# Moving the value-head transpose and its high/low split to the front of the attention slot, with the transpose bank's waits re-counted

A Trainium2 kernel in raw Bass, reviewed for correctness before it was run.

## The reference

~~~python
import numpy as np
import jax
import jax.numpy as jnp
def _softmax(x, axis=-1):
    return jax.nn.softmax(x, axis=axis)
def _gelu(x):
    return jax.nn.gelu(x, approximate=True)
def _silu(x):
    return jax.nn.silu(x)
def _sigmoid(x):
    return jax.nn.sigmoid(x)
def _layernorm(x, axis=-1, eps=1e-05):
    m = jnp.mean(x, axis=axis, keepdims=True)
    v = jnp.var(x, axis=axis, keepdims=True)
    return (x - m) / jnp.sqrt(v + eps)
def _scatter_add(tgt, idx, src, axis=0):
    return tgt.at[idx].add(src)
def _segment_sum(src, seg, n):
    return jax.ops.segment_sum(src, seg, n)
kernel_name = 'mk_decoder_postln_d1_seqx_r4_4fc5f6'
def setup_inputs(seed: int=0):
    np.random.seed(seed)
    _w = jnp.asarray
    def _rec_inputs():
        import jax
        import jax.numpy as jnp
        _rk = jax.random.key(seed)
        x = -0.000125 + 0.9999 * jax.random.normal(jax.random.fold_in(_rk, 1), (2, 512, 1024), jnp.float32)
        _lenS = 512 - jax.random.randint(jax.random.fold_in(_rk, 7), (2,), 0, max(1, 512 // 4) + 1, jnp.int32)
        _lenS2 = 1024 - jax.random.randint(jax.random.fold_in(_rk, 8), (2,), 0, max(1, 1024 // 4) + 1, jnp.int32)
        _ctx_4096P = jax.random.normal(jax.random.fold_in(_rk, 11), (2, 16, 1024), jnp.float32)
        _ctx_4096c = jax.random.dirichlet(jax.random.fold_in(_rk, 511), 0.3 * jnp.ones((16,), jnp.float32), (2, 1024))
        _ctx_4096t = jnp.einsum('bsk,bkd->bsd', _ctx_4096c, _ctx_4096P)
        _ctx_4096t = _ctx_4096t * jax.lax.rsqrt(jnp.mean(jnp.square(_ctx_4096t)) + 1e-12) * 0.953939
        ctx_4096 = -5.72187e-05 + 0.999849 * (_ctx_4096t + 0.3 * jax.random.normal(jax.random.fold_in(_rk, 611), (2, 1024, 1024), jnp.float32))
        return (x, ctx_4096)
    x, ctx_4096 = _rec_inputs()
    def _L0_attn_setup():
        import jax, jax.numpy as jnp
        import numpy as np
        D_MODEL = 1024
        N_Q = 32
        N_KV = 8
        HD = 128
        SLIDE = 128
        def _gqa_swa_attention(q, k, v, slide):
            B, Hq, N, D = q.shape
            Hkv = k.shape[1]
            G = Hq // Hkv
            qg = q.reshape(B, Hkv, G, N, D)
            scale = 1.0 / jnp.sqrt(jnp.asarray(D, q.dtype))
            s = jnp.einsum('bhgnd,bhmd->bhgnm', qg, k) * scale
            i = jnp.arange(N)[:, None]
            j = jnp.arange(N)[None, :]
            mask = j <= i
            if slide > 0:
                mask = mask & (i - j < slide)
            s = jnp.where(mask[None, None, None], s, jnp.asarray(-jnp.inf, s.dtype))
            p = jax.nn.softmax(s, axis=-1)
            o = jnp.einsum('bhgnm,bhmd->bhgnd', p, v)
            return o.reshape(B, Hq, N, D)
        key = jax.random.key(seed)
        ks = jax.random.split(key, 5)
        std = 0.01
        x = jax.random.normal(ks[0], (2, 512, D_MODEL), dtype=jnp.float32)
        wq = jax.random.normal(ks[1], (N_Q * HD, D_MODEL), dtype=jnp.float32) * std
        wk = jax.random.normal(ks[2], (N_KV * HD, D_MODEL), dtype=jnp.float32) * std
        wv = jax.random.normal(ks[3], (N_KV * HD, D_MODEL), dtype=jnp.float32) * std
        wo = jax.random.normal(ks[4], (D_MODEL, N_Q * HD), dtype=jnp.float32) * std
        return {'x': x, 'wq': wq, 'wk': wk, 'wv': wv, 'wo': wo}
    _L0_attn_all = _L0_attn_setup()
    _L0_attn_in = {k: v for k, v in _L0_attn_all.items() if k in ('wq', 'wk', 'wv', 'wo')}
    del _L0_attn_all
    def _L0_xattn_setup():
        import jax, jax.numpy as jnp
        import numpy as np
        QMIN = 0.0
        QMAX = 255.0
        def fake_quant(x, scale, zp):
            s = scale.reshape(())
            z = zp.reshape(())
            q = jnp.clip(jnp.round(x / s + z), QMIN, QMAX)
            return (q - z) * s
        key = jax.random.key(seed)
        k1, k2 = jax.random.split(key)
        B, M, K, N = (4, 512, 1024, 1024)
        x1 = jax.random.normal(k1, (B, M, K), dtype=jnp.float32)
        x2 = jax.random.normal(k2, (B, K, N), dtype=jnp.float32)
        x1_scale = jnp.full((1,), 8.0 / 255.0, dtype=jnp.float32)
        x1_zp = jnp.full((1,), 128.0, dtype=jnp.float32)
        x2_scale = jnp.full((1,), 8.0 / 255.0, dtype=jnp.float32)
        x2_zp = jnp.full((1,), 128.0, dtype=jnp.float32)
        return {'x1': x1, 'x2': x2, 'x1_scale': x1_scale, 'x1_zp': x1_zp, 'x2_scale': x2_scale, 'x2_zp': x2_zp}
    _L0_xattn_all = _L0_xattn_setup()
    _L0_xattn_in = {k: v for k, v in _L0_xattn_all.items() if k in ('x1_scale', 'x1_zp', 'x2_scale', 'x2_zp')}
    del _L0_xattn_all
    def _L0_ffn_setup():
        import jax, jax.numpy as jnp
        import numpy as np
        HIDDEN = 1024
        INTER = 2752
        def _ternary_quantize(w):
            scale = jnp.mean(jnp.abs(w))
            return jnp.clip(jnp.round(w / scale), -1.0, 1.0) * scale
        key = jax.random.key(seed)
        kx, kg, ku, kd = jax.random.split(key, 4)
        x = jax.random.normal(kx, (2, 512, HIDDEN), dtype=jnp.float32)
        w_gate = _ternary_quantize(jax.random.normal(kg, (INTER, HIDDEN), dtype=jnp.float32) * 0.02)
        w_up = _ternary_quantize(jax.random.normal(ku, (INTER, HIDDEN), dtype=jnp.float32) * 0.02)
        w_down = _ternary_quantize(jax.random.normal(kd, (HIDDEN, INTER), dtype=jnp.float32) * 0.02)
        return {'x': x, 'w_gate': w_gate, 'w_up': w_up, 'w_down': w_down}
    _L0_ffn_all = _L0_ffn_setup()
    _L0_ffn_in = {k: v for k, v in _L0_ffn_all.items() if k in ('w_gate', 'w_up', 'w_down')}
    del _L0_ffn_all
    return {'x': x, 'ctx_4096': ctx_4096, 'L0_attn_wq': _L0_attn_in['wq'], 'L0_attn_wk': _L0_attn_in['wk'], 'L0_attn_wv': _L0_attn_in['wv'], 'L0_attn_wo': _L0_attn_in['wo'], 'L0_xattn_x1_scale': _L0_xattn_in['x1_scale'], 'L0_xattn_x1_zp': _L0_xattn_in['x1_zp'], 'L0_xattn_x2_scale': _L0_xattn_in['x2_scale'], 'L0_xattn_x2_zp': _L0_xattn_in['x2_zp'], 'L0_ffn_w_gate': _L0_ffn_in['w_gate'], 'L0_ffn_w_up': _L0_ffn_in['w_up'], 'L0_ffn_w_down': _L0_ffn_in['w_down']}
def reference(x, ctx_4096, L0_attn_wq, L0_attn_wk, L0_attn_wv, L0_attn_wo, L0_xattn_x1_scale, L0_xattn_x1_zp, L0_xattn_x2_scale, L0_xattn_x2_zp, L0_ffn_w_gate, L0_ffn_w_up, L0_ffn_w_down):
    import jax
    import jax.numpy as jnp
    def _L0_attn_ref(x, wq, wk, wv, wo):
        import jax, jax.numpy as jnp
        import numpy as np
        D_MODEL = 1024
        N_Q = 32
        N_KV = 8
        HD = 128
        SLIDE = 128
        def _gqa_swa_attention(q, k, v, slide):
            B, Hq, N, D = q.shape
            Hkv = k.shape[1]
            G = Hq // Hkv
            qg = q.reshape(B, Hkv, G, N, D)
            scale = 1.0 / jnp.sqrt(jnp.asarray(D, q.dtype))
            s = jnp.einsum('bhgnd,bhmd->bhgnm', qg, k) * scale
            i = jnp.arange(N)[:, None]
            j = jnp.arange(N)[None, :]
            mask = j <= i
            if slide > 0:
                mask = mask & (i - j < slide)
            s = jnp.where(mask[None, None, None], s, jnp.asarray(-jnp.inf, s.dtype))
            p = jax.nn.softmax(s, axis=-1)
            o = jnp.einsum('bhgnm,bhmd->bhgnd', p, v)
            return o.reshape(B, Hq, N, D)
        B, N, _ = x.shape
        q = (x @ wq.T).reshape(B, N, N_Q, HD).transpose(0, 2, 1, 3)
        k = (x @ wk.T).reshape(B, N, N_KV, HD).transpose(0, 2, 1, 3)
        v = (x @ wv.T).reshape(B, N, N_KV, HD).transpose(0, 2, 1, 3)
        o = _gqa_swa_attention(q, k, v, SLIDE)
        o = o.transpose(0, 2, 1, 3).reshape(B, N, N_Q * HD)
        return o @ wo.T
    def _L0_xattn_ref(x1, x2, x1_scale, x1_zp, x2_scale, x2_zp):
        import jax, jax.numpy as jnp
        import numpy as np
        QMIN = 0.0
        QMAX = 255.0
        def fake_quant(x, scale, zp):
            s = scale.reshape(())
            z = zp.reshape(())
            q = jnp.clip(jnp.round(x / s + z), QMIN, QMAX)
            return (q - z) * s
        q1 = fake_quant(x1, x1_scale, x1_zp)
        q2 = fake_quant(x2, x2_scale, x2_zp)
        return jnp.matmul(q1, q2)
    def _L0_ffn_ref(x, w_gate, w_up, w_down):
        import jax, jax.numpy as jnp
        import numpy as np
        HIDDEN = 1024
        INTER = 2752
        def _ternary_quantize(w):
            scale = jnp.mean(jnp.abs(w))
            return jnp.clip(jnp.round(w / scale), -1.0, 1.0) * scale
        xf = x.astype(jnp.float32) / 128.0
        gate = jnp.einsum('bsh,ih->bsi', xf, w_gate)
        up = jnp.einsum('bsh,ih->bsi', xf, w_up)
        inter = jax.nn.silu(gate) * up
        inter_q = jnp.trunc(jnp.clip(inter * 128.0, -128.0, 127.0)).astype(jnp.int8)
        down = jnp.einsum('bsi,hi->bsh', inter_q.astype(jnp.float32), w_down)
        out = jnp.trunc(jnp.clip(down * 128.0, -128.0, 127.0)).astype(jnp.int8)
        return out
    x = _layernorm(x + _L0_attn_ref(x, L0_attn_wq, L0_attn_wk, L0_attn_wv, L0_attn_wo), axis=-1)
    x = _layernorm(x + _L0_xattn_ref(x, ctx_4096, L0_xattn_x1_scale, L0_xattn_x1_zp, L0_xattn_x2_scale, L0_xattn_x2_zp), axis=-1)
    x = _layernorm(x + _L0_ffn_ref(x, L0_ffn_w_gate, L0_ffn_w_up, L0_ffn_w_down), axis=-1)
    return x
_drawn_inputs = setup_inputs
def setup_inputs(seed=0):
    import zlib
    import numpy as np
    out = dict(_drawn_inputs(seed))
    spreads = {}
    factors = {'L0_attn_wq': 7.401, 'L0_attn_wk': 7.241}
    for name, (base, spread) in spreads.items():
        noise = np.random.default_rng([zlib.crc32(name.encode()), seed]).standard_normal(out[name].shape)
        drawn = base * np.exp(spread * noise) if base else spread * noise
        out[name] = jnp.asarray(drawn.astype(out[name].dtype))
    for name, factor in factors.items():
        out[name] = (out[name] * factor).astype(out[name].dtype)
    return out
~~~

## The kernel before

This version passed the check below.

Parts that the change does not touch are left out, as marked.

~~~python
from contextlib import ExitStack
import concourse.bass as bass
from concourse import mybir
F32 = mybir.dt.float32
F32R = mybir.dt.float32r
BF16 = mybir.dt.bfloat16
U32 = mybir.dt.uint32
U8 = mybir.dt.uint8
I32 = mybir.dt.int32
ALU = mybir.AluOpType
ACT = mybir.ActivationFunctionType
AX_X = mybir.AxisListType.X
P = 128
BATCH, SEQ, DM = 2, 512, 1024
TOK = BATCH * SEQ
TILES = TOK // P
TPB = SEQ // P
DC = DM // P
HQ, HKV, HD = 32, 8, 128
GROUP = HQ // HKV
UNITS = GROUP * BATCH
KCTX = 1024
KC = KCTX // P
FFN = 2752
FC = -(-FFN // P)
REST = FFN - (FC - 1) * P
SAMPLE = 256
HALF = 512
NH = DM // HALF
SCALE = float(HD) ** -0.5
EPS = 1e-5
MASKED = -3.0e38
ROUND = 12582912.0
QMAX = 255.0
LOW_BY_POOL = 6
CENTRE = 128.0
PA11, PS2, PA12, PS3, PS1, PA22, PS4 = range(7)
PRODUCTS = (PA11, PS2, PA12, PS3, PS1, PA22, PS4)
FIRST_ORDER = (PA11, PS1, PA12, PS2, PS3, PA22, PS4)
OPENS = (PA11, PS2, PS1, PA22)
QUADS = (HQ + 2 * HKV) // 2
KH = DC // 2
SLOT_PRODUCTS = ((0, 1, 2), (3, 4), (5, 6, 7), (8, 9), (10, 11), (12, 13))
PLAIN_BLOCKS = (PA11, PS1, PA12, PA22)
HEADS_FROM = 2
UNITS_FROM = HQ // 2 + HEADS_FROM
EARLY_STEPS = (2, 5), (1, 4), (0, 3, 6), (2, 4, 6)
EARLY_GU, EARLY_D = 2, 8
EARLY = EARLY_GU + EARLY_D
U_TILES = 3 * FC
def wait(engine, semaphore, count):
    if not isinstance(count, int) or count > 0:
        engine.wait_ge(semaphore, count)
def build(nc, x_rows, x_cols, w_att, ctx_rows, x1_scale, x1_zp, x2_scale, x2_zp, w_gu, w_down, out):
    with ExitStack() as stack:
        def sem(name):
            return stack.enter_context(nc.semaphore(name))
# ... lines 58 to 135 left out
        sample = place("sample", [P, 3, SAMPLE], F32, at_k + 34816)
        ctx_q = place("ctx_q", [P, BATCH * KC, KCTX], BF16, at_r4)
        ctx_raw = place("ctx_raw", [P, 2, KCTX], F32, at_r4 + 32768)
        at_t = xo_at[PS3]
# ... lines 140 to 146 left out
        x2_whole = place("x2_whole", [P, DC, P], F32, at_t + 20480)
        ctx_sum = place("ctx_sum", [P, BATCH, DM], F32, at_r4 + 32768)
        x_qt = place("x_qt", [P, 2, DC, P], BF16, at_r4 + 40960)
        at_x = xo_at[PA11]
# ... lines 151 to 177 left out
        ps = stack.enter_context(nc.psum_tensor("ps", [P, 8, HALF], F32))
# ... lines 179 to 221 left out
        v_high = sem("v_high")
        v_low = sem("v_low")
        scores_done = sem("scores_done")
        cur_copied = sem("cur_copied")
# ... lines 226 to 232 left out
        p_high = sem("p_high")
        p_low = sem("p_low")
        p_masked = sem("p_masked")
        pv_done = sem("pv_done")
# ... lines 237 to 312 left out
        k_rows = nc.dram_tensor("k_rows", (HKV, BATCH, P, SEQ), F32).ap()
        v_rows = nc.dram_tensor("v_rows", (HKV, BATCH, P, SEQ), F32).ap()
        q_rows = nc.dram_tensor("q_rows", (HKV, GROUP, BATCH, P, SEQ), F32).ap()
        wo_high = nc.dram_tensor("wo_high", (HKV + 1, GROUP, P, DM), F32).ap()
        wo_low = nc.dram_tensor("wo_low", (HKV + 1, GROUP, P, DM), F32).ap()
# ... lines 318 to 329 left out
        BLOCKS = (PA11, PA12, PS3, PS2, PS1, PA22, PS4)
# ... lines 331 to 354 left out
        X_ORDER = (X11, X12, X21, X22, PS1 + 10, PS2 + 10, PS3 + 10, PA22 + 10)
# ... lines 356 to 364 left out
        def x_arrived(engine, block, c):
            if block == X11:
                engine.wait_ge(x_part[block][c], 16)
            elif block == X12:
                engine.wait_ge(x_part[block][c // 2], 32)
            else:
# ... lines 371 to 390 left out
        def out_block(j, k, last):
            if j < 6:
                return -1, int(j >= 2), (2 * (j % 2) + k, 4 + 2 * (j % 2) + k)[j >= 2], int(j < 2 or j >= 4)
            if last:
                return 0, 0, k, j - 6
# ... lines 396 to 398 left out
        OUT_BLOCKS = HKV * 2 * TILES
        TILE_ADDED = [OUT_BLOCKS - 13, OUT_BLOCKS - 12] + [OUT_BLOCKS - 14 + 2 * t for t in range(2, TILES)]
        S1, Z1, S2, Z2, R1, R2, S12, NZ2S, NZ1S, KNZ2, SIZE_G, SIZE_U, SIZE_D, INV_G, INV_U, INV_D, SIZE_G128, SIZE_D128, TOP, TOP128, UNROUND = range(21)
        u_gu = nc.dram_tensor("u_gu", (FC + 10, 2, P, DM), F32).ap()
        u_dn = nc.dram_tensor("u_dn", (FC + 3, P, DM), BF16).ap()
# ... lines 404 to 418 left out
        def early_tile(n, k):
            if n < UNITS_FROM or n >= UNITS_FROM + len(EARLY_STEPS) or k not in EARLY_STEPS[n - UNITS_FROM]:
                return None
            before = EARLY_STEPS[:n - UNITS_FROM]
# ... lines 423 to 425 left out
        CONSTS = 10
        DN_TURNS = (FC - 6) // 4
        assert FC % 4 == 2 and DN_TURNS == TPB
        PAIRS = FC // 2
        def unit_of(m, by_batch):
            return (m % 2, m // 2) if by_batch else (m // 2, m % 2)
        U_STEPS = 3
        U_BANK = [6, 4, 0, 2]
# ... lines 434 to 442 left out
        def _(sp):
# ... lines 444 to 478 left out
            def load_key(g, b):
                wait(sp, k_low, g * BATCH + b)
                sp.dma_start(k_raw[:, :], k_rows[g if b < BATCH else g + 1, b % BATCH]).then_inc(k_loaded, 16)
            def load_value(g, b):
                wait(sp, vt_done, g * BATCH + b)
                sp.dma_start(v_raw[:, :], v_rows[g if b < BATCH else g + 1, b % BATCH]).then_inc(v_loaded, 16)
            def load_out(g, half):
                cols = slice(half * HALF, (half + 1) * HALF)
# ... lines 487 to 512 left out
            def tiles_slot(g, j, first, last):
# ... lines 514 to 518 left out
                if j > 0:
                    keep_tile(g, EARLY + j - 1)
                elif not (isinstance(g, int) and g == 1):
                    keep_tile(g - 1, EARLY + UNITS - 1)
                if j + 1 < UNITS:
                    load_tile(g, EARLY + j + 1)
                elif not last:
                    load_tile(g + 1, EARLY)
            def load_context(k, odd):
# ... lines 528 to 559 left out
            for block in (X11, X12, X21, X22):
                half, b = (block == X21 or block == X22), (block == X12 or block == X22)
                for c in range(KH):
                    part = {X11: c, X12: c // 2}.get(block, 0)
# ... lines 564 to 679 left out
        def _(pe):
# ... lines 681 to 711 left out
                        pe.wait_ge(c1_done, 2)
                    else:
                        pe.wait_ge(sums_done, n * 5 + (C_21 - 10))
                if i == PS4:
                    pe.wait_ge(sums_done, corner_count(n, C_22))
                for c in range(KH):
                    if opening:
                        pe.wait_ge(x_low, operand_count(i, c))
                    wh = wb_h[i][:, c * P:(c + 1) * P]
                    wl = wb_l[i][:, c * P:(c + 1) * P]
                    pe.matmul(prod_ps[i], wh, chunk(xo_h[i], c), start=(i in OPENS and c == 0), stop=False, skip_group_check=True)
                    pe.matmul(prod_ps[i], wh, chunk(xo_l[i], c), start=False, stop=False, skip_group_check=True)
                    last = pe.matmul(prod_ps[i], wl, chunk(xo_h[i], c), start=False, stop=(c == KH - 1), skip_group_check=True)
                last.then_inc(prod_done, 1)
            def scores(g, j):
                n = g * UNITS + j
                par, b, h = unit(j)
                pe.wait_ge(q_low, n + 1)
                if h == 0:
                    pe.wait_ge(k_low, g * BATCH + (b + 1))
                wait(pe, cur_copied, n)
                wait(pe, merged, n)
                for a in range(TPB):
                    keys = slice(max(a - 1, 0) * P, (a + 1) * P)
                    dst = score_ps[:, a, P if a == 0 else 0:2 * P]
                    qh = q_h[:, par, a * P:(a + 1) * P]
                    ql = q_l[:, par, a * P:(a + 1) * P]
                    pe.matmul(dst, qh, k_h[b][:, keys], start=True, stop=False)
                    pe.matmul(dst, qh, k_l[b][:, keys], start=False, stop=False)
                    last = pe.matmul(dst, ql, k_h[b][:, keys], start=False, stop=True)
                last.then_inc(scores_done, 1)
            def turn_probs(g, j):
                n = g * UNITS + j
                par, b, h = unit(j)
                pe.wait_ge(p_normed, n + 1)
                if h == 0:
                    pe.wait_ge(v_low, g * BATCH + (b + 1))
                wait(pe, p_low, n)
                for a in range(TPB):
                    last = pe.transpose(turn_ps[:, a * P:(a + 1) * P], prob[:, par, a, :], ident[:, :])
                last.then_inc(pt_done, 1)
            def values(g, j):
                n = g * UNITS + j
                par, b, h = unit(j)
                pe.wait_ge(p_masked, n + 1)
                wait(pe, o_low, n)
                for a in range(TPB):
                    wide = 2 if a < TPB - 1 else 1
                    dst = o_ps[:, a * P:(a + wide) * P]
                    vh = v_h[b][:, a, :]
                    vl = v_l[b][:, a, :]
                    ph = pm_h[:, a, 0:wide, :]
                    pl = pm_l[:, a, 0:wide, :]
                    pe.matmul(dst, vh, ph, start=(a == 0), stop=False, skip_group_check=True)
                    pe.matmul(dst, vh, pl, start=False, stop=False, skip_group_check=True)
                    last = pe.matmul(dst, vl, ph, start=False, stop=(a == TPB - 1), skip_group_check=True)
                last.then_inc(pv_done, 1)
            def turn_values(g, b):
                pe.wait_ge(v_loaded, g * BATCH * 16 + (b * 16 + 16))
                wait(pe, p_low, g * UNITS + b * GROUP)
                for a in range(TPB):
                    last = pe.transpose(turn_ps[:, a * P:(a + 1) * P], v_raw[:, a * P:(a + 1) * P], ident[:, :])
                last.then_inc(vt_done, 1)
            def out_product(m, into, t, half):
                wait(pe, y_added, m - 3)
                b, rows = t // TPB, slice(t % TPB * P, (t % TPB + 1) * P)
                for h in range(GROUP):
                    oh = o_h[b][:, h, rows]
                    ol = o_l[b][:, h, rows]
                    pe.matmul(into, oh, wo_h[half][:, h, :], start=(h == 0), stop=False)
                    pe.matmul(into, oh, wo_l[half][:, h, :], start=False, stop=False)
                    last = pe.matmul(into, ol, wo_h[half][:, h, :], start=False, stop=(h == GROUP - 1))
                last.then_inc(wo_done, 1)
            def out_slot(g, j, k, last):
                dg, b, t, half = out_block(j, k, last)
                if k == 0 and j in (2, 6):
                    pe.wait_ge(o_low, g * UNITS + (j - 2))
                if k == 0 and j == 0:
                    pe.wait_ge(wo_loaded[1], g * 32)
                if k == 0 and j == 6:
                    if isinstance(g, int) and g == 0:
                        pe.wait_ge(c1_done, copy_count(QUADS - 1, C_11))
                        pe.wait_ge(sums_done, corner_count(QUADS - 1, C_12))
                    pe.wait_ge(wo_loaded[0], g * 32 + 32)
                if k == 0 and j == 7 and last:
                    pe.wait_ge(wo_loaded[1], g * 32 + 32)
                out_product(g * 16 + (2 * j + k - 12), y_ps[(2 * j + k) % 4], t, half)
            def out_tile(t):
                if t == TPB:
                    pe.wait_ge(o_low, HKV * UNITS)
                for half in range(NH):
                    m = OUT_BLOCKS - 2 * (TILES - t) + half
                    pe.wait_ge(y_added, m - 1)
                    out_product(m, y_ps[2 + half], t, half)
            def slot_of(g, j, first, last):
                early = first and j < 6
                scores(g, j)
                if early:
                    for event in SLOT_PRODUCTS[j]:
                        product(*late_product(event))
                else:
                    out_slot(g, j, 0, last)
                if not first or j >= 2:
                    values(g, j - 2)
                if not first or j >= 1:
                    turn_probs(g, j - 1)
                if not early:
                    out_slot(g, j, 1, last)
                if j % GROUP == 0:
                    turn_values(g, j // GROUP)
            def sum_context(b, half):
                pe.wait_ge(ctx_quant, (b + 1) * KC)
                pe.wait_ge(cur_copied, HKV * UNITS)
                pe.wait_ge(merged, HKV * UNITS)
                wait(pe, sum_ready, b)
                for c in range(KC):
                    last = pe.matmul(bank(2 + half), ones_bf[:, :],
                                     ctx_quantised(b * KC + c)[:, half * HALF:(half + 1) * HALF],
                                     start=(c == 0), stop=(c == KC - 1))
                last.then_inc(sum_done, 1)
            turned_bf = bank(4).bitcast(BF16)
            def turn_quantised(t):
                pe.wait_ge(x_quant, t + 1)
                if t == 0:
                    pe.wait_ge(p_low, HKV * UNITS)
                wait(pe, xq_ready, t)
                for c in range(DC):
                    last = pe.transpose(turned_bf[:, c * P:(c + 1) * P], x_q[:, t % 2, c * P:(c + 1) * P], ident_bf[:, :])
                last.then_inc(xq_turned, 1)
            def cross(t):
                pe.wait_ge(xq_ready, t + 1)
                if t == 0:
                    pe.wait_ge(o_low, HKV * UNITS)
                    pe.wait_ge(y_added, OUT_BLOCKS - 12)
                    pe.wait_ge(sum_ready, 1)
                    pe.wait_ge(path_chosen, 1)
                wait(pe, shift_ready, t)
                for c in range(KC):
                    last = pe.matmul(bank(5)[:, 0:1], x_qt[:, t % 2, c, :], ones_bf[:, 0:1],
                                     start=(c == 0), stop=(c == KC - 1))
                last.then_inc(rows_summed, 1)
# ... lines 853 to 859 left out
            def turn_x2(t):
                pe.wait_ge(ln_done[1], t + 1)
                wait(pe, x2_copied, t)
                if t == 0:
                    pe.wait_ge(sum_ready, BATCH)
                for c in range(DC):
                    last = pe.transpose(bank(2 + c // 4)[:, (c % 4) * P:(c % 4 + 1) * P],
# ... lines 867 to 874 left out
                    turn_quantised(i - 2)
                if 3 <= i < TILES + 3:
                    cross(i - 3)
            plain_product(0, X11, 0, PA11, True, False)
            plain_product(1, X11, 7, PS1, True, False)
            plain_product(2, X12, 1, PA11, True, False)
            plain_product(3, X12, 6, PS1, True, False)
            plain_product(4, X21, 0, PA12, False, True)
            plain_product(5, X21, 7, PA22, False, True)
            plain_product(6, X22, 1, PA12, False, True)
            plain_product(7, X22, 6, PA22, False, True)
            for i in FIRST_ORDER:
                product(1, i, True)
            with pe.Fori(1, HQ // 4 + 1) as r:
                for odd in range(2):
                    for i in PRODUCTS:
                        product(r * 2 + odd, i)
            for n in range(HQ // 2 + HEADS_FROM, QUADS - 2):
                for i in PRODUCTS:
                    product(n, i)
            pe.wait_ge(consts, CONSTS)
            for j in range(UNITS):
                slot_of(0, j, True, False)
            with pe.Fori(1, HKV - 1) as g:
                for j in range(UNITS):
                    slot_of(g, j, False, False)
            g = HKV - 1
            for j in range(UNITS):
                slot_of(g, j, False, True)
            out_tile(2)
            values(g, 6)
            turn_probs(g, 7)
            sum_context(0, 0)
            sum_context(0, 1)
            out_tile(3)
            values(g, 7)
            sum_context(1, 0)
            sum_context(1, 1)
            pe.wait_ge(misfit_row, 1)
            pe.wait_ge(y_added, OUT_BLOCKS - 12)
            pe.matmul(bank(0)[:, 0:1], ones_bf[:, :], misfit[:, :], start=True, stop=True).then_inc(misfit_sum, 1)
            for i in range(2, TILES + 2):
                slot(i)
            def joined_products(m):
                i, b = unit_of(m, True)
                pe.wait_ge(u_loaded[1], (PAIRS - 1) * 32 + 16)
                pe.wait_ge(u_product, (PAIRS - 1) * 4 + m - 3)
                for c in range(DC):
                    w = w_h[:, 2, c * P:(c + 1) * P]
                    pe.matmul(bank(U_BANK[m]), w, xt_h[:, c, b * SEQ:(b + 1) * SEQ], start=(c == 0), stop=False)
                    last = pe.matmul(bank(U_BANK[m]), w, xt_l[:, c, b * SEQ:(b + 1) * SEQ], start=False, stop=(c == DC - 1))
                last.then_inc(u_done, 1)
            def unit_products(pair, m, by_batch, parts=(0, 1)):
                i, b = unit_of(m, by_batch)
                n = pair * 4 + m
                pe.wait_ge(u_loaded[i], pair * 32 + 32)
                wait(pe, u_product, n - 3)
                rows = slice(b * SEQ, (b + 1) * SEQ)
                for k in parts:
                    for c in range(DC):
                        w = w_h[:, 2 * i + k, c * P:(c + 1) * P]
                        dst = bank(U_BANK[m] + k)
                        pe.matmul(dst, w, xt_h[:, c, rows], start=(c == 0), stop=False)
# ... lines 938 to 1043 left out
        def _(act):
# ... lines 1045 to 1085 left out
            def key_high(g, b):
                act.wait_ge(k_loaded, g * BATCH * 16 + (b * 16 + 16))
                wait(act, scores_done, g * UNITS + (b - 1) * GROUP)
                act.activation(k_h[b % BATCH][:, :], k_raw[:, :], ACT.Copy).then_inc(k_high, 1)
            def value_high(g, b):
                act.wait_ge(vt_done, g * BATCH + (b + 1))
                wait(act, pv_done, g * UNITS + (b - 1) * GROUP)
                act.activation(v_h[b][:, :, :], qt(turn_ps), ACT.Copy).then_inc(v_high, 1)
# ... lines 1094 to 1122 left out
                act.wait_ge(wp_loaded[e], n * 16 + (16 - HEADS_FROM * 16))
                if isinstance(n, int):
                    if n == HEADS_FROM:
                        act.wait_ge(prod_done, 8)
                    else:
                        act.wait_ge(wp_kept[e], (n - HEADS_FROM) * 32)
                else:
                    act.wait_ge(wp_kept[e], n * 32 - HEADS_FROM * 32)
                act.activation(wp_h[e][:, :], wp_raw[e][:, :], ACT.Copy).then_inc(wp_high, 1)
            def make_tile(g, s):
                e = s % 2
                n = s // 2 if g is None else g * (UNITS // 2) + (s // 2 - UNITS // 2)
                act.wait_ge(fr_loaded[e], n * 16 + 16)
                wait(act, fu_kept[e], n * 16)
                if s == 0:
                    act.wait_ge(sizes_ready, 1)
                    act.wait_ge(wp_kept[1], 16 * HQ)
                act.activation(unit_at(s)[:, :], f_raw[place_of(s)][:, :], ACT.Copy, scale=param(INV_G + size_of(s))).then_inc(fu_made, 1)
            def scale_context(k, odd, loads):
                act.wait_ge(ctx_loaded[odd], loads * 16)
                act.activation(ctx_raw[:, odd, :], ctx_raw[:, odd, :], ACT.Relu,
                               bias=param(Z2), scale=param(R2)).then_inc(ctx_scaled, 1)
            def quantise_context(k, odd):
                act.wait_ge(ctx_rounded, k + 1)
                act.activation(ctx_q[:, k if isinstance(k, int) else bass.ds(k, 1), :], ctx_raw[:, odd, :], ACT.Identity,
                               bias=param(UNROUND)).then_inc(ctx_quant, 1)
            def slot_of(g, j, first, last):
                events = SLOT_PRODUCTS[j] if first and j < 6 else ()
                def late(event):
                    n, i = late_product(event)
                    behind(n, i, n + 1, (n + 1) // 2, (n + 1) % 2, n + 1 < QUADS)
                copy_current(g, j)
                if not (last and j == UNITS - 1):
                    query_high(g, j + 1)
                for k, odd, loads in contexts(g, j - 1, first, last):
                    quantise_context(k, odd)
                for event in events[:1]:
                    late(event)
                exponentials(g, j)
                for event in events[1:]:
                    late(event)
                if not first or j >= 2:
                    sums_high(g, j - 2)
                if first and j == 1:
                    act.wait_ge(fu_checked, EARLY)
                    act.wait_ge(fu_kept[1], 16 * EARLY // 2)
                if not first or j >= 1:
                    probs_high(g, j - 1)
                if j % GROUP == 2 and not (last and j > GROUP):
                    if first and j == 2:
                        act.wait_ge(w_low, block_count(QUADS - 2, PS4))
                    key_high(g, j // GROUP + 1)
                if j % GROUP == 0:
                    value_high(g, j // GROUP)
                for k, odd, loads in contexts(g, j, first, last):
                    act.wait_ge(prm_ready, 1)
                    scale_context(k, odd, loads)
                if not first:
                    make_tile(g, EARLY + j)
            plain_block(PA11, 0, 0, 0)
            for c in range(KH):
                x_split(X11, c)
            plain_block(PS1, 1, 0, 1)
            for c in range(KH):
                x_split(X12, c)
            plain_block(PA12, 0, 1, 2)
            plain_block(PA22, 1, 1, 1)
            for block in (X21, X22):
                for c in range(KH):
                    x_split(block, c)
            for c in range(KH):
                x_sum_split(PS1, c)
            block_high(1, 0, 1, PA11)
            plain_copy(0, 0, c_1)
            block_high(1, 0, 1, PS1)
            plain_copy(1, 7, c_3)
            plain_copy(2, 1, c_2)
            block_high(1, 0, 1, PA12)
            block_high(1, 0, 1, PS2)
            plain_copy(3, 6, c_22)
            for c in range(KH):
                x_sum_split(PS2, c)
            first_sum(1)
            block_high(1, 0, 1, PS3)
            for c in range(KH):
# ... lines 1208 to 1267 left out
            def columns_high(t):
                act.wait_ge(x2_turned, t + 1)
                if t == 0:
                    act.wait_ge(ctx_quant, BATCH * KC)
                act.activation(xt_h[:, :, t * P:(t + 1) * P], ps[:, 2:4, :].rearrange("p a (c q) -> p (a c) q", q=P),
                               ACT.Copy)
# ... lines 1274 to 1323 left out
            def unit_pair(pair, first):
                for m in range(4):
                    unit_silu(pair, m, False)
                    unit_size(pair, m)
                    if m > 0:
                        unit_store(pair, m - 1, first)
                    elif not first:
                        unit_store(pair - 1, 3, False)
            def last_pair():
# ... lines 1333 to 1382 left out
            def down_high(part, c, i, slot, fresh):
                n = c + part * FC
                act.wait_ge(d_loaded[i], (c - i) * 8 + (part * FC * 8 + 16))
                if fresh and part == 0:
                    act.wait_ge(gu_done, 2 * FC - 1 + c // 2)
                elif fresh and c == 3:
                    act.wait_ge(down_done, TPB)
                elif fresh:
                    act.wait_ge(d_used, FC - 3 + c)
                else:
# ... lines 1393 to 1451 left out
        def _(pool):
# ... lines 1453 to 1488 left out
            def key_low(g, b):
                pool.wait_ge(k_high, g * BATCH + (b + 1))
                pool.tensor_tensor(k_l[b % BATCH][:, :], k_raw[:, :], plain(k_h[b % BATCH][:, :]), ALU.subtract).then_inc(k_low, 1)
            def mask_probs(g, j):
                n = g * UNITS + j
                pool.wait_ge(p_low, n + 1)
                wait(pool, pv_done, n)
                pool.tensor_tensor(pm_l[:, :, 0, :], pt_l[:, :, :].bitcast(F32),
# ... lines 1497 to 1504 left out
            def slot_of(g, j, first, last):
# ... lines 1506 to 1508 left out
                for event in events:
                    n, i = late_product(event)
                    if n + 1 < QUADS:
                        behind(n + 1, (n + 1) % 2, i)
                if not first or j >= 1:
                    mask_probs(g, j - 1)
                if j % GROUP == 2 and not (last and j > GROUP):
# ... lines 1516 to 1601 left out
        def _(dve):
# ... lines 1603 to 1658 left out
            def behind(n, i, n1, r1, odd1, make):
# ... lines 1660 to 1668 left out
                if make and i in (PS1, PS4):
                    block_sum(n1, r1, odd1, i)
            def value_low(g, b):
                dve.wait_ge(v_high, g * BATCH + (b + 1))
                dve.tensor_tensor(v_l[b][:, :, :], qt(turn_ps), plain(v_h[b][:, :, :]), ALU.subtract).then_inc(v_low, 1)
            def softmax_bias(g, j):
                n = g * UNITS + j
# ... lines 1676 to 1693 left out
            def probs_low(g, j):
                dve.wait_ge(p_high, g * UNITS + (j + 1))
                dve.tensor_tensor(pt_l[:, :, :], qt(turn_ps), plain(pt_h[:, :, :]), ALU.subtract).then_inc(p_low, 1)
            def sums_low(g, j):
                par, b, h = unit(j)
# ... lines 1699 to 1715 left out
                dve.wait_ge(sample_loaded, 48)
                dve.scalar_tensor_tensor(out=sample[:, :, :], in0=sample[:, :, :], scalar=-1.0, in1=sample[:, :, :],
                                         op0=ALU.mult, op1=ALU.max).then_inc(size_step, 1)
                dve.wait_ge(size_step, 2)
                dve.tensor_reduce(prm[:, SIZE_G:SIZE_D + 1], sample[:, :, :], AX_X, ALU.max).then_inc(size_step, 1)
                dve.wait_ge(size_step, 3)
                dve.reciprocal(prm[:, INV_G:INV_D + 1], prm[:, SIZE_G:SIZE_D + 1])
                dve.tensor_scalar(param(SIZE_G128), param(SIZE_G), 1.0 / 128.0, None, ALU.mult)
                dve.tensor_scalar(param(SIZE_D128), param(SIZE_D), 128.0, None, ALU.mult).then_inc(sizes_ready, 1)
            def add_misfits(n, s):
                dve.wait_ge(fu_checked, n + 1)
                wait(dve, fu_added, n)
                dve.tensor_tensor(misfits[:, 0:1], misfits[:, 0:1], misfits[:, 1 + s % 2:2 + s % 2], ALU.add).then_inc(fu_added, 1)
            def check_tile(g, s):
                n = s if g is None else g * UNITS + (s - UNITS)
                dve.wait_ge(fu_made, n + 1)
                raw = f_raw[place_of(s)][:, :]
                unit = f_down[place_of(s)][:, :] if is_down(s) else plain(f_unit[place_of(s)][:, :])
                if s >= 1:
                    add_misfits(n - 1, s - 1)
                dve.scalar_tensor_tensor(out=raw, in0=unit, scalar=param(SIZE_G + size_of(s)), in1=raw, op0=ALU.mult,
                                         op1=ALU.not_equal, accum_out=misfits[:, 1 + s % 2:2 + s % 2]).then_inc(fu_checked, 1)
            def round_context(k, odd):
                dve.wait_ge(ctx_scaled, k + 1)
                dve.tensor_scalar(ctx_raw[:, odd, :], ctx_raw[:, odd, :], QMAX, ROUND, ALU.min,
                                  ALU.add).then_inc(ctx_rounded, 1)
            def slot_of(g, j, first, last):
                events = SLOT_PRODUCTS[j] if first and j < 6 else ()
                def late(event):
                    n, i = late_product(event)
                    behind(n, i, n + 1, (n + 1) // 2, (n + 1) % 2, n + 1 < QUADS)
                softmax_bias(g, j)
                for event in events[:1]:
                    late(event)
                if not events:
                    add_slot(g, j, 0, last)
                if not first and j > 0:
                    check_tile(g, EARLY + j - 1)
                normalise(g, j)
                for event in events[1:]:
                    late(event)
                if not first or j >= 2:
                    sums_low(g, j - 2)
                if not first or j >= 1:
                    probs_low(g, j - 1)
                if not events:
                    add_slot(g, j, 1, last)
                if j % GROUP == 0:
                    value_low(g, j // GROUP)
                if not first and j == UNITS - 1:
                    check_tile(g, EARLY + j)
                for k, odd, loads in contexts(g, j, first, last):
                    round_context(k, odd)
            for block in (X11, X12, X21, X22):
                for c in range(KH):
                    x_rest(block, c)
            for c in range(KH):
                x_sums(PS1, c)
            for c in range(KH):
                dve.wait_ge(x_sum, c + 1)
                x_sum_rest(PS1, c)
            for i in (PS1, PS3, PS2, PS4):
                block_sum(1, 0, 1, i)
            for c in range(KH):
                for i in (PS3, PS2, PA22):
                    x_sums(i, c)
            for i in (PS2, PS3):
                for c in range(KH):
                    dve.wait_ge(x_sum, KH + 3 * c + 3)
                    x_sum_rest(i, c)
            second_sum(1)
            for c in range(KH):
                x_sum_rest(PA22, c)
            third_sum(1)
            block_sum(2, 1, 0, PS3)
            block_sum(2, 1, 0, PS2)
            for i in (PS1, PA22, PS4):
                behind(1, i, 2, 1, 0, True)
            with dve.Fori(1, HQ // 4 + 1) as r:
                for odd in range(2):
# ... lines 1796 to 1826 left out
            def context_sums(b):
                dve.wait_ge(sum_done, (b + 1) * NH)
                dve.wait_ge(ctx_quant, BATCH * KC)
                dve.tensor_scalar(ctx_sum[:, b, :], ps[:, 2:4, :].rearrange("p a n -> p (a n)"),
                                  param(KNZ2), param(NZ1S), ALU.add, ALU.mult).then_inc(sum_ready, 1)
            LN_STEPS = 7
# ... lines 1833 to 1863 left out
            def round_rows(t):
                dve.wait_ge(x_scaled_done, t + 1)
                dve.tensor_scalar(x_scaled[:, t % 2, :], x_scaled[:, t % 2, :], QMAX, ROUND, ALU.min,
                                  ALU.add).then_inc(x_rounded, 1)
            def cross_add(t):
# ... lines 1869 to 1874 left out
            def choose_path():
                dve.wait_ge(misfit_sum, 1)
                dve.tensor_scalar(general[:, :], bank(0)[:, 0:1], 1.0, None, ALU.min).then_inc(path_chosen, 1)
            def columns_low(t):
                dve.wait_ge(x2_copied, t + 1)
# ... lines 1880 to 1952 left out
            def unit_truncate(pair, m):
# ... lines 1954 to 1958 left out
                dve.wait_ge(u_sized, n + 1)
                then(1, dve.tensor_scalar(u_round[:, :], sizes, 128.0, ROUND, ALU.min, ALU.add))
                then(2, rounded_up(sizes, u_round[:, :], sizes))
                then(3, integer_part(sizes, u_round[:, :], sizes))
# ... lines 1963 to 1972 left out
            Y_STEPS = 4
            def unit_finish(t, half):
# ... lines 1975 to 1982 left out
                dve.wait_ge(y_read, n + 1)
                then(1, dve.tensor_scalar(rounded, sizes, 128.0, ROUND, ALU.min, ALU.add))
                then(2, rounded_up(whole, rounded, sizes))
                then(3, integer_part(whole, rounded, whole))
                then(4, dve.tensor_tensor(whole, whole, y_sign[:, half, :], ALU.mult))
                dve.scalar_tensor_tensor(out=resid[:, t, cols], in0=whole, scalar=127.0, in1=resid[:, t, cols],
                                         op0=ALU.min, op1=ALU.add).then_inc(y_added2, 1)
                if half == 0:
                    ln_link(2, t - 1, Y_STEPS)
                dve.wait_ge(y_added2, n + 1)
                ln_half(2, t, half)
            def truncate(pair, m):
# ... lines 1995 to 2001 left out
                then(1, size(act_a[:, :], act_v[:, m % 2, :]))
                then(2, dve.tensor_scalar(act_r[:, :], act_a[:, :], 128.0, ROUND, ALU.min, ALU.add))
                then(3, rounded_up(act_d[:, :], act_r[:, :], act_a[:, :]))
                then(4, integer_part(act_d[:, :], act_r[:, :], act_d[:, :]))
                then(5, with_sign(act_d[:, :], act_d[:, :], act_v[:, m % 2, :]))
                wait(dve, inter_done, n - 1)
                dve.tensor_scalar(act_i[:, m % 2, :], act_d[:, :], 127.0, None, ALU.min).then_inc(bounded, 1)
            TRUNC_STEPS = 5
            def copy_right(part, t):
                dve.wait_ge(down_done, part * TPB + t + 1)
                dve.tensor_copy(dn_v[:, t, HALF:DM], bank(t * NH + 1)).then_inc(dn_right, 1)
            DN_STEPS = 6
            G_STEPS = 6
            def finish(n, t):
# ... lines 2016 to 2019 left out
                then(1, size(dn_a[:, :], value))
                then(2, dve.tensor_scalar(dn_r[:, :], dn_a[:, :], 128.0, ROUND, ALU.min, ALU.add))
                then(3, rounded_up(dn_d[:, :], dn_r[:, :], dn_a[:, :]))
                then(4, integer_part(dn_d[:, :], dn_r[:, :], dn_d[:, :]))
                then(5, with_sign(dn_d[:, :], dn_d[:, :], value))
                then(6, dve.scalar_tensor_tensor(out=resid[:, n, :], in0=dn_d[:, :], scalar=127.0, in1=resid[:, n, :],
                                                 op0=ALU.min, op1=ALU.add))
                x = resid[:, n, :]
                def after(k, instruction):
# ... lines 2029 to 2073 left out
def kernel(x, ctx_4096, L0_attn_wq, L0_attn_wk, L0_attn_wv, L0_attn_wo, L0_xattn_x1_scale, L0_xattn_x1_zp,
# ... lines 2075 to 2089 left out
    arrays = {
        "x_rows": x.reshape(TILES, P, DM),
        "x_cols": x.reshape(TOK, DM).T.reshape(DC, P, TOK),
        "w_att": np.concatenate([k_tiles, v_tiles, q_tiles, o_tiles], axis=1),
        "ctx_rows": np.asarray(ctx_4096).reshape(BATCH * KC, P, KCTX),
        "x1_scale": np.asarray(L0_xattn_x1_scale),
        "x1_zp": np.asarray(L0_xattn_x1_zp),
# ... lines 2097 to 2103 left out
    args = [nc.dram_tensor(n, a.shape, mybir.dt.from_np(a.dtype), kind="ExternalInput").ap() for n, a in arrays.items()]
    out = nc.dram_tensor("out", (TILES, P, DM), F32, kind="ExternalOutput").ap()
    build(nc, *args, out)
    r = run_bass_kernel_spmd(nc, [arrays], core_ids=[0])
    return r.results[0]["out"].reshape(BATCH, SEQ, DM)
~~~

## The change

Every fourth slot of the attention pipeline transposes a new value block through `turn_ps` and splits it into `v_h` and `v_l`. The change issues that transpose and both halves of the split at the start of the slot, so they overlap the scores and output products and no longer sit at the tail. `turn_values` now follows the probability transpose of two units back, so its `p_low` wait drops by one. The probability transpose that follows it in the same slot waits on `v_low`, so that it does not overwrite the values before they are read.

~~~diff
--- before.py
+++ after.py
@@ -739,13 +739,15 @@
                     pe.matmul(dst, qh, k_h[b][:, keys], start=True, stop=False)
                     pe.matmul(dst, qh, k_l[b][:, keys], start=False, stop=False)
                     last = pe.matmul(dst, ql, k_h[b][:, keys], start=False, stop=True)
                 last.then_inc(scores_done, 1)
-            def turn_probs(g, j):
+            def turn_probs(g, j, last=False):
                 n = g * UNITS + j
                 par, b, h = unit(j)
                 pe.wait_ge(p_normed, n + 1)
-                if h == 0:
+                if h == GROUP - 1:
+                    wait(pe, v_low, g * BATCH + min(b + 2, BATCH + 1 if not last or b == 0 else BATCH))
+                elif h == 0:
                     pe.wait_ge(v_low, g * BATCH + (b + 1))
                 wait(pe, p_low, n)
                 for a in range(TPB):
                     last = pe.transpose(turn_ps[:, a * P:(a + 1) * P], prob[:, par, a, :], ident[:, :])
@@ -767,9 +769,9 @@
                     last = pe.matmul(dst, vl, ph, start=False, stop=(a == TPB - 1), skip_group_check=True)
                 last.then_inc(pv_done, 1)
             def turn_values(g, b):
                 pe.wait_ge(v_loaded, g * BATCH * 16 + (b * 16 + 16))
-                wait(pe, p_low, g * UNITS + b * GROUP)
+                wait(pe, p_low, g * UNITS + (b * GROUP - 1))
                 for a in range(TPB):
                     last = pe.transpose(turn_ps[:, a * P:(a + 1) * P], v_raw[:, a * P:(a + 1) * P], ident[:, :])
                 last.then_inc(vt_done, 1)
             def out_product(m, into, t, half):
@@ -804,8 +806,10 @@
                     pe.wait_ge(y_added, m - 1)
                     out_product(m, y_ps[2 + half], t, half)
             def slot_of(g, j, first, last):
                 early = first and j < 6
+                if j % GROUP == 0:
+                    turn_values(g, j // GROUP)
                 scores(g, j)
                 if early:
                     for event in SLOT_PRODUCTS[j]:
                         product(*late_product(event))
@@ -816,10 +820,8 @@
                 if not first or j >= 1:
                     turn_probs(g, j - 1)
                 if not early:
                     out_slot(g, j, 1, last)
-                if j % GROUP == 0:
-                    turn_values(g, j // GROUP)
             def sum_context(b, half):
                 pe.wait_ge(ctx_quant, (b + 1) * KC)
                 pe.wait_ge(cur_copied, HKV * UNITS)
                 pe.wait_ge(merged, HKV * UNITS)
@@ -902,9 +904,9 @@
             for j in range(UNITS):
                 slot_of(g, j, False, True)
             out_tile(2)
             values(g, 6)
-            turn_probs(g, 7)
+            turn_probs(g, 7, True)
             sum_context(0, 0)
             sum_context(0, 1)
             out_tile(3)
             values(g, 7)
@@ -1150,8 +1152,10 @@
                 events = SLOT_PRODUCTS[j] if first and j < 6 else ()
                 def late(event):
                     n, i = late_product(event)
                     behind(n, i, n + 1, (n + 1) // 2, (n + 1) % 2, n + 1 < QUADS)
+                if j % GROUP == 0:
+                    value_high(g, j // GROUP)
                 copy_current(g, j)
                 if not (last and j == UNITS - 1):
                     query_high(g, j + 1)
                 for k, odd, loads in contexts(g, j - 1, first, last):
@@ -1171,10 +1175,8 @@
                 if j % GROUP == 2 and not (last and j > GROUP):
                     if first and j == 2:
                         act.wait_ge(w_low, block_count(QUADS - 2, PS4))
                     key_high(g, j // GROUP + 1)
-                if j % GROUP == 0:
-                    value_high(g, j // GROUP)
                 for k, odd, loads in contexts(g, j, first, last):
                     act.wait_ge(prm_ready, 1)
                     scale_context(k, odd, loads)
                 if not first:
@@ -1743,8 +1745,10 @@
                 events = SLOT_PRODUCTS[j] if first and j < 6 else ()
                 def late(event):
                     n, i = late_product(event)
                     behind(n, i, n + 1, (n + 1) // 2, (n + 1) % 2, n + 1 < QUADS)
+                if j % GROUP == 0:
+                    value_low(g, j // GROUP)
                 softmax_bias(g, j)
                 for event in events[:1]:
                     late(event)
                 if not events:
@@ -1759,10 +1763,8 @@
                 if not first or j >= 1:
                     probs_low(g, j - 1)
                 if not events:
                     add_slot(g, j, 1, last)
-                if j % GROUP == 0:
-                    value_low(g, j // GROUP)
                 if not first and j == UNITS - 1:
                     check_tile(g, EARLY + j)
                 for k, odd, loads in contexts(g, j, first, last):
                     round_context(k, odd)
~~~

## The check

The check is the build for the chip, then a run in the instruction-level simulator with its race detector on. The run must end, and the outputs must be finite and agree with the reference within bounds. The ways it can end:

A. it passes
B. a data race: two accesses to the same memory (SBUF, PSUM or DRAM) that nothing orders, a PSUM bank conflict among them
C. a semaphore race: a wait that different increments can meet, or an increment or clear that is not ordered with a wait and can change what the wait sees
D. deadlock or hang: instructions wait on each other for ever, whether the build finds the cycle, the simulator stops, or the run times out
E. NaN or inf turns up in an output or on the way
F. wrong values: finite, but they differ from the reference by more than the check allows
G. a read of memory that was never written or still holds another tile's data, or an access out of bounds
H. the build refuses the kernel: no space, an operand or instruction that the hardware rules do not allow, or a check of the builder such as low-precision accumulation
I. the chip stops the program with an error

## The review, before the run

**Order on the shared bank.** `turn_ps` is a single bank. PE writes it in `turn_values` and `turn_probs`. ACT reads it in `value_high` and `probs_high`, and DVE in `value_low` and `probs_low`. In a slot with j % 4 == 0 the PE order is now `turn_values(g, j//4)`, `scores`, `values(g, j-2)`, `turn_probs(g, j-1)`.

**`turn_values` after the previous reader.** The preceding writer is `turn_probs` of unit N-2, where N = g*8 + b*4. Its last read raises `p_low` to N-1, and the new wait is `g * UNITS + (b * GROUP - 1)`. ACT's read is covered because `probs_low` waits on `p_high`. For g=0, b=0 the count is -1 and `wait` skips it. Safe.

**`turn_probs` after `turn_values`.** It needs `value_low` of the block just transposed. That also covers ACT, since `value_low` waits on `v_high`. The unit has h == 3, so the new branch applies. The required counts are:
- Slot 4, called as `turn_probs(g, 3)`: b=0, need g*2+2. The code gives min(2, 3) = 2. Correct.
- Tail, `turn_probs(g, 7, True)`: b=1 and the code gives min(3, 2) = 2, so `v_low` 16 at g=7. Reachable.
- Slot 0 of g ≥ 1, called as `turn_probs(g, -1)`: here `g` is already the new group, so the need is g*2+1.

**The least trusted place is that third case.** The result depends on `unit(-1)`, whose definition is not shown.
- If `unit` folds j into the group (for instance `j % UNITS // GROUP`), then b=1 and h=3. The wait becomes g*2 + min(3, 3) = g*2+3.
- If it uses plain `j // GROUP`, then b=-1 and the wait is g*2+1, which is right.

With folding, at g=1 slot 0 PE waits for `v_low` >= 5. Two increments came from g=0, and `value_low(1, 0)` makes three. The fourth needs `turn_values(1, 1)` in PE's slot 4, and the fifth needs `turn_values(2, 0)` in the next trip. Both are behind the blocked wait in PE's own stream, so PE never moves again.

The old `turn_probs` could not reveal which form `unit` has. It read b for a wait only when h == 0, which j=-1 never meets. `v_h[b]` would accept 1 or -1 alike if it is a Python sequence. Two things point to folding. Helpers called with j-2 want a true batch index. The arm `BATCH + 1 if not last` matters only for a non-last unit with b=1 and h=3, and the sole such call is j=-1. That arm counts as if `g` were the unit's own group, yet the call passes the following group.

**Other checks.**
- `v_h[b]` reuse: `value_high` still waits `pv_done` for g*8 + (b-1)*4, exactly the previous group's last use of that block. `v_l` follows through `v_high`. Safe.
- First use of new values: `turn_probs` with h == 0 still waits `v_low`, and `values` follows through `p_masked`. Safe.
- Cross-engine cycle from moving `value_high` and `value_low` first: they need PE's slot start, whose `v_loaded` and `p_low` waits need only work from slot j-1 or earlier. No cycle.
- Late products in group 0: the plain products appear to use banks 0, 1, 6 and 7, while `turned_bf` and its `p_low` wait point to bank 4 for the turns. The earlier transpose meets no product.
- `v_raw`: the DMA load waits on `vt_done`, which now comes earlier. `load_value(0, 0)` must be issued before slot 0's products, and that SP code is hidden. Small risk.
- `v_h` and `v_l` are written earlier in slots 0 and 4. An overlay with buffers of the late products that nothing orders would be a race, and the placements are hidden. Small risk.
- Semaphore producers are unchanged, with one engine each for the semaphores that the change touches. Arithmetic, shapes and dtypes are unchanged.

Chances: A 26%, B 6%, C 1%, D 63%, E 0.5%, F 2%, G 1%, H 0.5%, I 0%.

Forecast: D

## The result

The version deadlocked.

~~~text
DeadlockException: Deadlock detected!
simulate(): machine quiescent with 6 timeline(s) still parked — deadlock:
  core 0 I-2801: parked on SemWait { wait: SyncWait { sync_type: semaphore, id: 149, ant_name: Some("v_low"), wait_mode: sem_ge_reg, wait_value: None, wait_reg: Some("PE_tmp_2798") }, receive_overhead_ns: 12 }
  core 0 I-6592: parked on SemWait { wait: SyncWait { sync_type: semaphore, id: 158, ant_name: Some("pt_done"), wait_mode: sem_ge_reg, wait_value: None, wait_reg: Some("Activation_tmp_6564") }, receive_overhead_ns: 4 }
  core 0 I-714: parked on SemWait { wait: SyncWait { sync_type: semaphore, id: 136, ant_name: Some("q_low"), wait_mode: sem_ge_imm, wait_value: Some(11), wait_reg: None }, receive_overhead_ns: 0 }
  core 0 I-8083: parked on SemWait { wait: SyncWait { sync_type: semaphore, id: 160, ant_name: Some("p_low"), wait_mode: sem_ge_reg, wait_value: None, wait_reg: Some("Pool_tmp_8075") }, receive_overhead_ns: 8 }
  core 0 I-9177: parked on SemWait { wait: SyncWait { sync_type: semaphore, id: 159, ant_name: Some("p_high"), wait_mode: sem_ge_reg, wait_value: None, wait_reg: Some("DVE_tmp_9151") }, receive_overhead_ns: 7 }
  core 0 I-9179: parked on DeviceAcquire { device: Engine { engine: DVE, component: WAIT_STAGE }, role: OTHER, parts: DeviceParts { mask: 65535, mode: 0 } }
  Core 0: ACT waits for PE, PE waits for DVE, DVE waits for ACT.
  The program has branches, so an instruction said to be still to come may never run.
  Core 0: ACT is stuck at I-6592 (EventSemaphore, just before kernel.py:1113): pt_done (Sem158) is 7 and must be >= 8. PE I-2805 (Matmult, kernel.py:753) would add 1, but comes 4 instructions after I-2801, where PE is stuck; 16 more instructions would add to it.
  Core 0: PE is stuck at I-2801 (EventSemaphore, just before kernel.py:753): v_low (Sem149) is 3 and must be >= 5. DVE I-9150 (TensorTensor, kernel.py:1675) adds 1 on each pass of its loop, and DVE is stuck in that loop at I-9177; 3 more instructions would add to it.
  Core 0: DVE is stuck at I-9177 (TensorTensor, kernel.py:1698): p_high (Sem159) is 7 and must be >= 8. ACT I-6593 (Activation, kernel.py:1113) would add 1, but comes 1 instruction after I-6592, where ACT is stuck; 16 more instructions would add to it.
  Core 0: PL is stuck at I-8083 (RegisterAlu, just before kernel.py:1498): p_low (Sem160) is 7 and must be >= 8. DVE I-9177 (TensorTensor, kernel.py:1698) would add 1, but DVE is stuck at it; 16 more instructions would add to it.
[cut]
~~~

## The repair

A later version passed the same check. Against the failing version:

~~~diff
--- before.py
+++ after.py
@@ -734,24 +734,24 @@
                 for a in range(TPB):
                     keys = slice(max(a - 1, 0) * P, (a + 1) * P)
                     dst = score_ps[:, a, P if a == 0 else 0:2 * P]
                     qh = q_h[:, par, a * P:(a + 1) * P]
                     ql = q_l[:, par, a * P:(a + 1) * P]
                     pe.matmul(dst, qh, k_h[b][:, keys], start=True, stop=False)
                     pe.matmul(dst, qh, k_l[b][:, keys], start=False, stop=False)
                     last = pe.matmul(dst, ql, k_h[b][:, keys], start=False, stop=True)
                 last.then_inc(scores_done, 1)
-            def turn_probs(g, j, last=False):
+            def turn_probs(g, j):
                 n = g * UNITS + j
                 par, b, h = unit(j)
                 pe.wait_ge(p_normed, n + 1)
-                if h == GROUP - 1:
-                    wait(pe, v_low, g * BATCH + min(b + 2, BATCH + 1 if not last or b == 0 else BATCH))
+                if h == GROUP - 1 and j + 1 < UNITS:
+                    pe.wait_ge(v_low, g * BATCH + ((j + 1) // GROUP + 1))
                 elif h == 0:
                     pe.wait_ge(v_low, g * BATCH + (b + 1))
                 wait(pe, p_low, n)
                 for a in range(TPB):
                     last = pe.transpose(turn_ps[:, a * P:(a + 1) * P], prob[:, par, a, :], ident[:, :])
                 last.then_inc(pt_done, 1)
             def values(g, j):
                 n = g * UNITS + j
                 par, b, h = unit(j)
@@ -899,19 +899,19 @@
                 slot_of(0, j, True, False)
             with pe.Fori(1, HKV - 1) as g:
                 for j in range(UNITS):
                     slot_of(g, j, False, False)
             g = HKV - 1
             for j in range(UNITS):
                 slot_of(g, j, False, True)
             out_tile(2)
             values(g, 6)
-            turn_probs(g, 7, True)
+            turn_probs(g, 7)
             sum_context(0, 0)
             sum_context(0, 1)
             out_tile(3)
             values(g, 7)
             sum_context(1, 0)
             sum_context(1, 1)
             pe.wait_ge(misfit_row, 1)
             pe.wait_ge(y_added, OUT_BLOCKS - 12)
             pe.matmul(bank(0)[:, 0:1], ones_bf[:, :], misfit[:, :], start=True, stop=True).then_inc(misfit_sum, 1)
~~~

## Which parts matter

Each of these was run through the same check:

- only the part of the repair at lines 747 to 748 (from `if h == GROUP - 1:`) of the failing version: passed the check
- only the part of the repair at lines 908 to 908 (from `turn_probs(g, 7, True)`) of the failing version: deadlocked, as before

## Why

The fault is the new wait in `turn_probs`: `wait(pe, v_low, g * BATCH + min(b + 2, BATCH + 1 if not last or b == 0 else BATCH))`. Its count is right when `g` is the group the unit belongs to. The call made in slot 0 passes the following group.

In slot 0 of a group after the first, PE runs `turn_probs(g, j - 1)` with j = 0, that is `turn_probs(g, -1)`. The unit meant is number 7 of the previous group, but `g` is already the new one. The wait is for `v_low` >= 5, so at g=1 the formula used b=1 and h=3: 1 * 2 + min(3, 3) = 5. Counted from the unit's own group, 0 * 2 + 3 = 3 would have been right. The count is too high by one whole BATCH.

The trip can be counted. In group 0 `turn_probs` runs in slots 1 to 7 for units 0 to 6, which gives `pt_done` = 7. The eighth is `turn_probs(1, -1)`, in the first trip of `with pe.Fori(1, HKV - 1) as g:`. The message says the same: `pt_done (Sem158) is 7 and must be >= 8`.

PE's code order in that trip is `turn_values(1, 0)` at the head of slot 0, then the blocked wait in `turn_probs(1, -1)`, then `turn_values(1, 1)` in slot 4, and `turn_values(2, 0)` in the next trip. DVE has raised `v_low` for blocks (0,0), (0,1) and (1,0), so it is 3. The fourth and fifth increments need the two later transposes, which stand behind the wait in PE's own stream.

The other engines close the ring the tool prints. `value_low(1, 1)` comes in DVE's slot 4, but DVE is held in slot 0 at `probs_low`, waiting for `p_high` >= 8. ACT would raise `p_high`, but is held in front of its `probs_high` work, waiting for `pt_done` >= 8. PE would raise `pt_done` just after the blocked wait. Pool's `mask_probs`, held on `p_low` >= 8, waits for DVE and is not part of the ring.

The repair that removes it is lines 747 to 748. The new count, `g * BATCH + ((j + 1) // GROUP + 1)`, is derived from the slot that issues the call rather than from the unit's block:
- j = -1 gives g*2 + 1, which is 3 at g=1, the value already reached.
- j = 3 gives g*2 + 2, as before.

Each names the block that PE transposed at the head of the same slot, so the transpose it depends on stands ahead of the wait in PE's stream. It still holds PE until `value_low` has read `turn_ps`. The needed order is kept and the count corrected, so this is a cure.

`j + 1 < UNITS` drops the wait for the tail call at j=7. No value transpose comes between unit 6 and that call, and PE had already waited for the same count at units 3 and 4 of that group.

The part runs decide: lines 747 to 748 alone passed, while the call at line 908 alone deadlocked as before. That call, and the `last` parameter of the signature that goes with it, are tidying. Moving the transposes and splits to the head of the slot is not at fault, and neither is the `p_low` count of `b * GROUP - 1`; both stay in the passing version.

The body of `unit` is left out. The count of 5 shows the b and h it yields for j=-1, not how it is written.

## On a chip

Yes: PE would wait for increments that only its own later instructions can bring about, so the kernel would never finish. The hang-debugging page of the Trainium skill gives an unsatisfiable set of semaphore waits as a cause of kernel hangs; no run on a chip is shown.

## The review in hindsight

The review was right, both in the letter and in the mechanism. The deciding step was to evaluate the new formula for each kind of call of `turn_probs` that takes the new branch, the slot-0 call with j=-1 included: "the need is g*2+1", against "g*2 + min(3, 3) = g*2+3". It then placed the transposes that the missing increments need behind the wait in PE's own stream, in slot 4 and the next trip. The tool's values, 3 held and 5 wanted, are the ones it predicted for g=1.

It also named what it could not see, the body of `unit`, and gave the other outcome for a plain `j // GROUP`. One of its two grounds for preferring the folded form can be checked in the diff: the arm `BATCH + 1 if not last` changes the count only in the j=-1 call, since in the slot-4 call `b + 2` is the minimum either way. No real flaw shows in the steps that led to the forecast. The chance it left for a pass came from the line it could not read.

## What to carry to other kernels

When a software pipeline calls a helper with a shifted index such as `j - 1` and an unshifted group, evaluate every semaphore count for the wrapped call in the first steady trip. A block number folded into the previous group must not be added to the new group's base. For each new wait, find the instruction that makes the last needed increment, and check that its chain of producers does not pass through a later instruction of the waiting engine. The repair took the count from the slot that issues the transpose, which removed the mismatch here.
